# A change to a kernel

A Trainium2 kernel in raw Bass. Each change is traced through the code before it is run; then its result is given, and at the end why.

## The inputs

From the reference program:

~~~python
kernel_name = 'mk_conv_attn_hybrid_d2_conv_nhwc512_r2_f02397'
~~~

The reference program's inputs, by name, type and shape:

~~~text
x: float32 [8, 56, 56, 256]
L0_conv_W_u: float32 [512, 256]
L0_conv_b_u: float32 [512]
L0_conv_W_v: float32 [512, 256]
L0_conv_b_v: float32 [512]
L0_conv_W_o: float32 [256, 512]
L0_conv_b_o: float32 [256]
L0_conv_rpe_in_w: float32 [256, 2]
L0_conv_rpe_in_b: float32 [256]
L0_conv_rpe_h_w: float32 [3, 256, 256]
L0_conv_rpe_h_b: float32 [3, 256]
L0_conv_rpe_out_w: float32 [512, 256]
L0_conv_rpe_out_b: float32 [512]
L1_attn_W_qkv: float32 [768, 256]
L1_attn_W_proj: float32 [256, 256]
L1_attn_b_proj: float32 [256]
L1_ffn_fc1_w: float32 [1024, 256]
L1_ffn_fc1_b: float32 [1024]
L1_ffn_fc2_w: float32 [128, 1024]
L1_ffn_fc2_b: float32 [128]
~~~

## The kernel

This version passes the check below. Parts that the changes do not touch are left out, as marked.

~~~python
from contextlib import ExitStack
import numpy as np
import concourse.bass as bass
from concourse import mybir
F32 = mybir.dt.float32
F32R = mybir.dt.float32r
ACT = mybir.ActivationFunctionType
ALU = mybir.AluOpType
AX = mybir.AxisListType
BATCH, SIDE, CH = 8, 56, 256
TOKENS = SIDE * SIDE
WIDE = 512
# ... lines 13 to 17 left out
HALVES = CH // 128
CHUNK_ROWS = 8
CHUNK = CHUNK_ROWS * SIDE
CHUNKS = TOKENS // CHUNK
TILE = 2 * SIDE
TILES = CHUNK // TILE
GAP = 64
SPAN = GAP + SIDE
GROUP = 4
# ... lines 27 to 30 left out
HIDDEN = 1024
# ... lines 32 to 38 left out
def shape_constants():
# ... lines 40 to 86 left out
    interp = np.zeros((CH, CH // 2), np.float32)
# ... lines 88 to 93 left out
def product(nc, out, weights, data, start, stop):
    passes = [(0, 0), (0, 1), (1, 0)]
    for i, (a, b) in enumerate(passes):
        last = nc.tensor.matmul(out, weights[a], data[b], start=start and i == 0, stop=stop and i == len(passes) - 1)
    return last
# ... lines 99 to 108 left out
    def sb(self, name, shape, dtype=F32):
        return self.phase.enter_context(self.nc.sbuf_tensor(f"{self.tag}_{name}", shape, dtype))
    def ps(self, name, shape):
        return self.phase.enter_context(self.nc.psum_tensor(f"{self.tag}_{name}_ps", shape, F32))
    def sem(self, name):
        self.semaphores.append(self.nc.alloc_semaphore(name=f"{self.tag}_{name}"))
        return self.semaphores[-1]
def kernel_rows_phase(nc, d, gn_rows):
    PER_STEP = 5
    with Tools(nc, "kr") as T:
# ... lines 119 to 122 left out
        w_in = [T.sb(f"w_in_{part}", [6, CH], F32R) for part in ("high", "both")]
        w_h = [T.sb(f"w_h_{part}", [128, RPE_LAYERS, HALVES, CH], F32R) for part in ("high", "low")]
        w_out = [T.sb(f"w_out_{part}", [128, HALVES, WIDE], F32R) for part in ("high", "low")]
        bias_rows = [T.sb(f"bias_rows_{part}", [128, RPE_LAYERS, CH], F32R) for part in ("high", "both")]
# ... lines 127 to 129 left out
        ident = T.sb("ident", [128, 128])
# ... lines 131 to 136 left out
        rect = [[T.sb(f"rect{u}_{part}", [128, HALVES, RPE_CHUNK], F32R) for part in ("high", "low")] for u in range(2)]
# ... lines 138 to 162 left out
        stored = [T.sem(f"stored{u}") for u in range(2)]
# ... lines 164 to 186 left out
        with nc.Block() as block:
            @block.sync
            def _(sp):
# ... lines 190 to 221 left out
            def _(pool):
# ... lines 223 to 231 left out
            def _(pe):
# ... lines 233 to 354 left out
            def _(act):
# ... lines 356 to 399 left out
            def _(dve):
# ... lines 401 to 434 left out
                def low_parts(s, n):
# ... lines 436 to 519 left out
def columns_phase(nc, d):
    with Tools(nc, "co") as T:
        raw_fwd = T.sb("raw_fwd", [2 * SIDE, 2, POINTS])
        raw_taps = T.sb("raw_taps", [TAPS, 3, POINTS])
        parts = ("high", "low")
# ... lines 525 to 542 left out
        PAIRS = BATCH // 2
# ... lines 544 to 575 left out
        with nc.Block() as block:
            @block.sync
            def _(sp):
# ... lines 579 to 586 left out
                def step(k, i, more, more2):
                    for pair in range(PAIRS):
                        if more2 or (more and pair + LOW_AHEAD < PAIRS):
                            next_v(k, pair + LOW_AHEAD)
                        if pair == 1 and more2:
                            sp.wait_ge(low_taps, k + 2)
                            load_taps(sp, k, 2)
                        done(sp, y_ready, k * BATCH + 2 * pair + 1)
                        store_y(sp, k, pair)
# ... lines 596 to 606 left out
            def _(pe):
# ... lines 608 to 633 left out
                def step(k, i, more, more2):
                    for b in range(LAG, BATCH):
                        if b == BATCH // 2 + 1 and more:
                            spectrum(k + 1)
                        forward(k, b)
                        inverse(k, b - LAG)
                    for b in range(LAG):
                        if more:
                            forward(k + 1, b)
                        inverse(k, BATCH - LAG + b)
# ... lines 644 to 652 left out
            def _(act):
# ... lines 654 to 665 left out
                def step(k, i, more, more2):
                    for b in range(BATCH):
                        if b == 0 and more:
                            split_taps(k + 1)
                        if b == BATCH // 2 and more:
                            spectrum(k + 1, 1 - i)
                        ahead = pair_ahead(k, b, more, HIGH_AHEAD)
                        if ahead:
                            split_v(*ahead)
                        done(act, inv_mm, k * BATCH + b)
                        if b % 2 == 0:
                            act.wait_ge(y_stored[b // 2], k * 32)
                        nc.scalar.activation(y_out[:, b, :], y_ps[b % 2][:2 * SIDE, :], ACT.Copy).then_inc(y_ready, 1)
# ... lines 679 to 691 left out
            def _(dve):
# ... lines 693 to 726 left out
            def _(pool):
                pool.sem_inc(combined, SLOTS)
                def step(k, i, more, more2):
                    for b in range(BATCH):
                        pool.wait_ge(real_terms, k * BATCH + b + 1)
                        buffer_free(pool, inv_mm, k * BATCH + b)
                        nc.gpsimd.tensor_tensor(prod[b % 2][:, :WIDE], direct[b % 2][:, :WIDE], direct[b % 2][:, WIDE:],
                                                ALU.subtract).then_inc(real_ready, 1)
                        done(pool, multiplied, k * BATCH + b)
                        nc.gpsimd.tensor_tensor(prod[b % 2][:, WIDE:], cross[b % 2][:, :WIDE], cross[b % 2][:, WIDE:],
                                                ALU.add).then_inc(combined, 1)
# ... lines 738 to 741 left out
def project_phase(nc, d, gn_rows):
    with Tools(nc, "pr") as T:
        parts = ("high", "low")
# ... lines 745 to 748 left out
        ident = T.sb("ident", [128, 128])
# ... lines 750 to 765 left out
        loaded = [T.sem(f"loaded{j}") for j in range(GROUP)]
# ... lines 767 to 776 left out
        def all_steps(eng, step):
            with eng.Fori(0, GROUPS - 1) as s:
                for j in range(GROUP):
                    step(s, j, GROUP)
            for j in range(GROUP):
                step(GROUPS - 1, j, GROUP - 1 - j)
        def columns(j, width=1):
            return slice(j % GROUP * TILES, (j % GROUP + width) * TILES)
        with nc.Block() as block:
            @block.sync
            def _(sp):
                def load(s, j):
                    rows = d["x_rows"][GROUP * s + j]
                    for r in range(2):
                        sp.dma_start(x_in[j][r * GAP:r * GAP + SIDE, :, :], rows[r]).then_inc(loaded[j], 16)
# ... lines 792 to 808 left out
                def step(s, j, left):
                    if left >= GROUP:
                        sp.wait_ge(gx_ready, s * GROUP + j + 1)
                        load(s + 1, j)
                    if j % 2 == 0:
                        store_inv(s, j // 2)
                    store_rows(s, j)
# ... lines 816 to 820 left out
            def _(pool):
                for j in range(GROUP):
                    nc.gpsimd.memset(x_in[j][:], 0.0).then_inc(cleared, 1)
                def normalise(s, j):
                    n = s * GROUP + j
                    scale, shift = (gn_rows[:, n // CHUNKS, r * CH:(r + 1) * CH].unsqueeze(1).to_broadcast([128, TILES, CH])
                                    for r in range(2))
                    pool.wait_ge(loaded[j], s * 32 + 32)
                    if s:
                        pool.wait_ge(xt_mm, n + 1 - GROUP)
                        pool.wait_ge(squared, n + 1 - GROUP)
                    nc.gpsimd.tensor_tensor(gx[j][:], x_in[j][:], scale, ALU.mult).then_inc(scaled, 1)
                    pool.wait_ge(scaled, n)
                    if n == 1:
                        pool.wait_ge(gx_ready, 1)
                    nc.gpsimd.tensor_tensor(gx[j][:], gx[j][:], shift, ALU.add).then_inc(gx_ready, 1)
# ... lines 837 to 839 left out
            def _(pe):
                def front(s, j):
                    n = s * GROUP + j
                    pe.wait_ge(gx_ready, n + 1)
                    pe.wait_ge(low_x, n)
                    for h in range(HALVES):
                        for t in range(TILES):
                            last = nc.tensor.transpose(xt_ps[h][:, t * 128:t * 128 + SPAN],
                                                       gx[j % GROUP][:SPAN, t, h * 128:(h + 1) * 128], ident[:SPAN, :SPAN])
                    last.then_inc(xt_mm, 1)
# ... lines 850 to 866 left out
                def step(s, j, left):
                    if left:
                        front(s, j + 1)
                    for t in range(LAG, TILES):
                        project(s, j, t)
                    for t in range(LAG):
                        row_pass(s, j, t)
                    for t in range(LAG):
                        if left:
                            project(s, j + 1, t)
                    for t in range(LAG, TILES):
                        row_pass(s, j, t)
# ... lines 879 to 886 left out
            def _(act):
# ... lines 888 to 963 left out
            def _(dve):
# ... lines 965 to 973 left out
                def low_part(s, j):
                    dve.wait_ge(high_x, s * GROUP + j + 1)
                    high, low = x_t[j % 2]
                    for h in range(HALVES):
                        last = nc.vector.tensor_tensor(low[:, h, :, :], xt_ps[h][:].rearrange("p (t k) -> p t k", t=TILES)[:, :, :SPAN],
                                                       high[:, h, :, :].bitcast(F32), ALU.subtract)
                    last.then_inc(low_x, 1)
# ... lines 981 to 992 left out
                def step(s, j, left):
                    bias(s, j, 2)
                    if left:
                        low_part(s, j + 1)
                    bias(s, j, 3)
                    take_row(s, j, 0)
                    take_row(s, j, 1)
                    if j % 2 == 1 and left:
                        invert(s, (j + 1) // 2)
                    if left:
                        bias(s, j + 1, 0)
                        bias(s, j + 1, 1)
                    take_row(s, j, 2)
                    take_row(s, j, 3)
# ... lines 1007 to 1026 left out
def mix_phase(nc, d, gn_rows):
    with Tools(nc, "mx") as T:
        parts = ("high", "low")
# ... lines 1030 to 1035 left out
        ident = T.sb("ident", [128, 128])
# ... lines 1037 to 1068 left out
        PAIRS = BATCH * CHUNKS // 2
# ... lines 1070 to 1084 left out
        def all_steps(eng, step):
# ... lines 1086 to 1100 left out
        with nc.Block() as block:
            @block.sync
            def _(sp):
# ... lines 1104 to 1156 left out
            def _(pool):
# ... lines 1158 to 1161 left out
                def normalise(s, u):
                    g = s * 2 + u
                    scale, shift = (gn_rows[:TILE, g // CHUNKS, r * CH:(r + 1) * CH].unsqueeze(1).to_broadcast(each) for r in range(2))
                    pool.wait_ge(x_loaded[u], s * 16 + 16)
                    if s:
                        pool.wait_ge(resid_ready, g - 1)
                        pool.wait_ge(xt_mm, s * 4 + (u - 1) * 2)
                    nc.gpsimd.tensor_tensor(gx[u][:], x_in[u][:], scale, ALU.mult).then_inc(scaled_x, 1)
                    pool.wait_ge(scaled_x, g)
                    if g == 1:
                        pool.wait_ge(gx_ready, 1)
                    nc.gpsimd.tensor_tensor(gx[u][:], gx[u][:], shift, ALU.add).then_inc(gx_ready, 1)
# ... lines 1174 to 1197 left out
            def _(pe):
# ... lines 1199 to 1305 left out
            def _(act):
# ... lines 1307 to 1317 left out
                def take_mixed(s, u, t):
# ... lines 1319 to 1321 left out
                    nc.scalar.activation(mixed[t][0][:].rearrange("p c (r k) -> p c r k", r=2), in_rows(turn_ps[0][:]),
                                         ACT.Copy).then_inc(high_mixed, 1)
                def normalise(s, u, pair):
                    g = s * 2 + u
                    act.wait_ge(shift_ready, g + 1)
                    act.wait_ge(nt_mm, g * HALVES + 2)
                    once_past(act, n1_stored[u], s * 16)
                    for t in (2 * pair, 2 * pair + 1):
                        last = nc.scalar.activation(n1[u][:, t, :], t1[u][:, t, :], ACT.Identity, bias=shift[u][:, t:t + 1],
                                                    scale=inv[u][:, t:t + 1])
                    if pair == 1:
                        last.then_inc(n1_ready, 1)
                def take_norm(s, u):
                    act.wait_ge(nt_mm, (s * 2 + u) * HALVES + 5)
                    once_past(act, nt_stored[u], s * 16)
                    nc.scalar.activation(n1_t[u][:, 0, :], turn_ps[1][:, :CHUNK], ACT.Copy).then_inc(nt0_ready, 1)
# ... lines 1338 to 1346 left out
                def take_root(s, u):
# ... lines 1348 to 1350 left out
                    nc.scalar.activation(root[:], moments[:, :, 1], ACT.Sqrt, bias=eps[:]).then_inc(rooted, 1)
# ... lines 1352 to 1392 left out
                nc.scalar.activation(w_u[0][:], raw_u[:], ACT.Copy).then_inc(high_consts, 1)
# ... lines 1394 to 1396 left out
                nc.scalar.activation(w_o[0][:], raw_o[:], ACT.Copy).then_inc(high_consts, 1)
# ... lines 1398 to 1401 left out
                for u in range(2):
                    act.wait_ge(t1_stored[u], 16 * PAIRS)
                    act.wait_ge(nt_stored[u], 16 * PAIRS)
                    act.wait_ge(n1_stored[u], 16 * PAIRS)
            @block.vector
            def _(dve):
                def low_part_x(s, u, h):
                    dve.wait_ge(high_x, (s * 2 + u) * HALVES + h + 1)
                    nc.vector.tensor_tensor(x_t[u][1][:, h, :, :SIDE], turn_ps[1][:, :CHUNK].rearrange("p (r q) -> p r q", q=SIDE),
                                            x_t[u][0][:, h, :, :SIDE].bitcast(F32), ALU.subtract).then_inc(low_x, 1)
                def scale_gate(s, u, t):
# ... lines 1413 to 1417 left out
                    nc.vector.scalar_tensor_tensor(out=u_pre[t % 2][:], in0=u_ps[t % 2][:SPAN, :], scalar=inv_in[u][:SPAN, t:t + 1],
                                                   in1=u_bias[:SPAN, :], op0=ALU.mult, op1=ALU.add).then_inc(u_biased, 1)
                def mix(s, u, t):
# ... lines 1421 to 1424 left out
                    nc.vector.tensor_tensor(gated[t % 2][:], gate[t][:], y_ps[t % 2][:SPAN, :], ALU.mult).then_inc(gated_ready, 1)
                def low_part_mixed(s, u, t):
                    n = (s * 2 + u) * TILES + t
                    dve.wait_ge(high_mixed, n + 1)
                    nc.vector.tensor_tensor(mixed[t][1][:].rearrange("p c (r k) -> p c r k", r=2), in_rows(turn_ps[0][:]),
                                            mixed[t][0][:].bitcast(F32).rearrange("p c (r k) -> p c r k", r=2),
                                            ALU.subtract).then_inc(low_mixed, 1)
# ... lines 1432 to 1454 left out
                def invert(s, u):
                    g = s * 2 + u
                    dve.wait_ge(rooted, g + 1)
                    nc.vector.reciprocal(inv[u][:], root[:]).then_inc(inverted, 1)
                    dve.wait_ge(inverted, g + 1)
                    nc.vector.scalar_tensor_tensor(out=shift[u][:], in0=moments[:, :, 0], scalar=-1.0, in1=inv[u][:],
                                                   op0=ALU.mult, op1=ALU.mult).then_inc(shift_ready, 1)
                def take_norm(s, u):
                    dve.wait_ge(nt_mm, (s * 2 + u) * HALVES + 6)
                    once_past(dve, nt_stored[u], s * 16)
                    nc.vector.tensor_copy(n1_t[u][:, 1, :], turn_ps[1][:, :CHUNK]).then_inc(nt1_ready, 1)
# ... lines 1466 to 1510 left out
                nc.vector.tensor_tensor(gx[0][:], x_in[0][:], scale0, ALU.mult).then_inc(scaled0, 1)
# ... lines 1512 to 1518 left out
                nc.vector.tensor_tensor(w_u[1][:], raw_u[:], w_u[0][:].bitcast(F32), ALU.subtract).then_inc(low_consts, 1)
# ... lines 1520 to 1523 left out
                nc.vector.tensor_tensor(w_o[1][:], raw_o[:], w_o[0][:].bitcast(F32), ALU.subtract).then_inc(low_consts, 1)
                dve.wait_ge(consts_in, 16 * len(loads))
# ... lines 1526 to 1528 left out
def attention_phase(nc, d):
    with Tools(nc, "at") as T:
# ... lines 1531 to 1533 left out
        GROUP = 32
# ... lines 1535 to 1539 left out
        w_qk = [T.sb(f"w_qk_{part}", [128, HALVES, QK], F32R) for part in ("high", "low")]
# ... lines 1541 to 1543 left out
        ident = T.sb("ident", [128, 128])
# ... lines 1545 to 1549 left out
        n_t = [[T.sb(f"n_t{i}_{part}", [128, HALVES, CHUNK], F32R) for part in ("high", "low")] for i in range(2)]
# ... lines 1551 to 1553 left out
        part = [T.sb(f"part{i}", [128, BLOCKS, CHUNKS]) for i in range(2)]
# ... lines 1555 to 1561 left out
        rows = [T.sb(f"rows_{part}", [COMPACT, CHUNK], F32R) for part in ("high", "low")]
# ... lines 1563 to 1571 left out
        bank = [T.ps(f"bank{i}", [128, 512]) for i in range(8)]
# ... lines 1573 to 1612 left out
        def at_least(eng, sem, value):
            if not (isinstance(value, int) and value <= 0):
                eng.wait_ge(sem, value)
        def wait_link(eng, im, name):
            eng.wait_ge(link, im.b * LINKS + ALL_LINKS[name])
# ... lines 1618 to 1623 left out
        with nc.Block() as block:
            @block.sync
            def _(sp):
                sp.dma_start(raw_w, d["w_qkv"][:, :, :QK]).then_inc(raw_in, 16)
                sp.dma_start(raw_spread, d["spread"]).then_inc(raw_in, 16)
                def load(im, i):
                    at_least(sp, high_ready, im.b * CHUNKS + i - 1)
                    at_least(sp, low_ready, im.b * CHUNKS + i - 1)
                    sp.dma_start(n_raw[im.slot(i)][:], d["n1_t"][im.b * CHUNKS + i]).then_inc(n_loaded[im.slot(i)], 16)
                first = Image(0, 0)
                load(first, 0)
                load(first, 1)
                for tile, name in loads:
                    sp.dma_start(tile[:], d[name]).then_inc(consts_in, 16)
                sp.dma_start(w_v[:], d["w_qkv"][:, :, QK:]).then_inc(consts_in, 16)
# ... lines 1639 to 1642 left out
                def back(im, front, beyond):
# ... lines 1644 to 1672 left out
                    for j in range(CHUNKS):
                        sp.wait_ge(t2_ready, b * SUMS + (j + 1) * TILES // 2)
                        sp.dma_start(d["t2_tiles"][b * CHUNKS + j], t1[j % HELD][:]).then_inc(t2_stored[j % HELD], 16)
# ... lines 1676 to 1684 left out
            def _(pool):
                nc.gpsimd.memset(sel[:], 0.0).then_inc(cleared, 1)
                pool.wait_ge(consts_in, 16 * (len(loads) + 1))
                def back(im, front, beyond):
                    for j in range(CHUNKS):
                        pool.wait_ge(t1_loaded[j % HELD], (im.b * T1_USES[j % HELD] + j // HELD + 1) * 16)
                        nc.gpsimd.tensor_tensor(t1[j % HELD][:], t1[j % HELD][:],
                                                p_bias[:].unsqueeze(1).to_broadcast([TILE, TILES, CH]), ALU.add).then_inc(t1_biased, 1)
                over_images(pool, back)
            @block.tensor
            def _(pe):
                pe.wait_ge(split_consts, 3)
                def unit(im, u):
                    j, x = divmod(u, BLOCKS)
                    pe.wait_ge(low_ready, im.b * CHUNKS + j + 1)
# ... lines 1700 to 1817 left out
                pe.wait_ge(consts_in, 16 * (len(loads) + 1))
                over_images(pe, back)
            @block.scalar
            def _(act):
                act.wait_ge(raw_in, 16 * 2)
                nc.scalar.activation(w_qk[0][:], raw_w, ACT.Copy).then_inc(split_consts, 1)
                nc.scalar.activation(spread[:], raw_spread, ACT.Copy).then_inc(split_consts, 1)
                def high_part(im, i):
                    act.wait_ge(n_loaded[im.slot(i)], im.loads_of_slot(i) * 16)
                    at_least(act, qt_mm, im.b * UNITS + (i - 1) * BLOCKS)
                    nc.scalar.activation(n_t[im.slot(i)][0][:], n_raw[im.slot(i)][:], ACT.Copy).then_inc(high_ready, 1)
# ... lines 1829 to 1833 left out
                def back(im, front, beyond):
# ... lines 1835 to 1867 left out
                    nc.scalar.activation(kv_out[:].rearrange("p h c -> p (h c)"), kv_out_ps[:], ACT.Copy).then_inc(kv_out_ready, 1)
# ... lines 1869 to 1874 left out
                first = Image(0, 0)
# ... lines 1876 to 1888 left out
            def _(dve):
                dve.wait_ge(raw_in, 16 * 2)
                dve.wait_ge(split_consts, 1)
                nc.vector.tensor_tensor(w_qk[1][:], raw_w, w_qk[0][:].bitcast(F32), ALU.subtract).then_inc(split_consts, 1)
                def low_part(im, i):
                    dve.wait_ge(high_ready, im.b * CHUNKS + i + 1)
                    high, low = n_t[im.slot(i)]
                    nc.vector.tensor_tensor(low[:], n_raw[im.slot(i)][:], high[:].bitcast(F32), ALU.subtract).then_inc(low_ready, 1)
                def step(name, instruction):
                    instruction.then_inc(link, 1)
# ... lines 1899 to 1912 left out
                def back(im, front, beyond):
# ... lines 1914 to 1957 left out
                    def scale_keys(n):
# ... lines 1959 to 1962 left out
                        each = of_chunk.unsqueeze(3).to_broadcast([TILE, 2, HB, HEAD])
                        heads = "p (x h c) -> p x h c"
                        nc.vector.tensor_tensor(keys[n % KEYS][:].rearrange(heads, x=2, c=HEAD),
                                                key_ps[n % 2][:TILE, :CH].rearrange(heads, x=2, c=HEAD), each, ALU.mult
                                                ).then_inc(key_scaled, 1)
                    dve.wait_ge(turned, b + 1)
                    for n in range(NT):
# ... lines 1970 to 1972 left out
                        if n == 12:
                            dve.wait_ge(alloc_ready, b + 1)
                            step("factor", nc.vector.tensor_tensor(factor[:], inv_flow[:], alloc[:], ALU.mult))
# ... lines 1976 to 1982 left out
                    step("z_factor", nc.vector.tensor_scalar(z_factor[:], z_inv[:], TOKENS / V_SCALE, None, ALU.mult))
                    wait_link(dve, im, "z_factor")
                    dve.wait_ge(kv_mm, b + 1)
                    for h in range(HALVES):
                        last = nc.vector.scalar_tensor_tensor(out=kv[:, h, :], in0=kv_ps[:, h * 128:(h + 1) * 128],
                                                              scalar=z_factor[:, h:h + 1], in1=same_head[:],
                                                              op0=ALU.mult, op1=ALU.mult)
                    step("kv", last)
                    def take_update(j):
                        dve.wait_ge(fb_mm, b * CHUNKS + j + 1)
                        for h in range(HALVES):
                            if j >= 2:
                                dve.wait_ge(proj_mm, b * SUMS + (j - 1) * TILES // 2)
                            nc.vector.tensor_tensor(upd_t[j % 2][:, h, :], fb_ps[j % 2 * HALVES + h][:, :CHUNK],
                                                    qk[:, h, j * CHUNK:(j + 1) * CHUNK], ALU.mult).then_inc(upd_ready, 1)
# ... lines 1998 to 2011 left out
                                                    t1[j % HELD][:, 2 * pair:2 * pair + 2, :], ALU.add).then_inc(t2_ready, 1)
                    for j in range(CHUNKS):
                        take_update(j)
                        if beyond and j == 4:
                            low_part(ahead.after(), 0)
                        if j:
                            add_residual(j - 1)
                            if front and j == CHUNKS - 1:
                                sum_tokens(ahead)
                            measure(j - 1)
                    add_residual(CHUNKS - 1)
                    if beyond:
                        low_part(ahead.after(), 1)
                    measure(CHUNKS - 1)
                first = Image(0, 0)
                for i in range(CHUNKS):
                    low_part(first, i)
                low_part(first.after(), 0)
                low_part(first.after(), 1)
                dve.wait_ge(consts_in, 16 * (len(loads) + 1))
                dve.wait_ge(cleared, 1)
                sum_tokens(first)
                over_images(dve, back)
def ffn_phase(nc, d):
    with Tools(nc, "ff") as T:
        NB = HIDDEN // 128
# ... lines 2038 to 2207 stand in the diff
                even, odd = (stats[:, :, :, 3 * r:3 * r + 3].rearrange("p b n c -> p (b n) c") for r in range(2))
                nc.vector.tensor_tensor(mean2[:], even[:, :, 1], odd[:, :, 1], ALU.add).then_inc(halves_ready, 1)
                nc.vector.tensor_tensor(diff[:], even[:, :, 1], odd[:, :, 1], ALU.subtract).then_inc(halves_ready, 1)
                nc.vector.tensor_tensor(spread2[:], even[:, :, 2], odd[:, :, 2], ALU.add).then_inc(halves_ready, 1)
                dve.wait_ge(halves_ready, 3)
                nc.vector.scalar_tensor_tensor(out=square[:], in0=diff[:], scalar=0.25, in1=diff[:], op0=ALU.mult, op1=ALU.mult
                                               ).then_inc(square_ready, 1)
                dve.wait_ge(square_ready, 1)
                nc.vector.scalar_tensor_tensor(out=diff[:], in0=spread2[:], scalar=1.0 / CH, in1=square[:], op0=ALU.mult, op1=ALU.add
                                               ).then_inc(spread_ready, 1)
                dve.wait_ge(spread_ready, 1)
                nc.vector.tensor_scalar(var[:], diff[:], LN_EPS, None, ALU.add).then_inc(var_ready, 1)
                dve.wait_ge(rooted, 1)
                nc.vector.reciprocal(norms[:, :, 0], root[:]).then_inc(inverted, 1)
                dve.wait_ge(inverted, 1)
# ... lines 2223 to 2274 stand in the diff
    chunks = BATCH * CHUNKS
    scratch("kern_rows", (ROWS, TAPS_PAD, WIDE))
    scratch("inv_cols", (chunks // 2, 128, 2 * TILES))
    scratch("v_rows", (ROWS, BATCH, SIDE, WIDE))
    scratch("y_rows", (ROWS, BATCH, SIDE, WIDE))
    scratch("t1_tiles", (chunks, TILE, TILES, CH))
    scratch("n1_t", (chunks, 128, HALVES, CHUNK))
    scratch("n1_tok", (chunks, TILE, TILES, CH))
    scratch("t2_tiles", (chunks, TILE, TILES, CH))
    scratch("t2_stats", (BATCH, TILE, CHUNKS * TILES, 6))
    flat = "b i j c -> (b i j) c"
    d["x_tiles"] = d["x"].rearrange(flat).rearrange("(g t p) c -> g p t c", t=TILES, p=TILE)
    d["x_rows"] = d["x"].rearrange(flat).rearrange("(g t r p) c -> g r p t c", t=TILES, r=2, p=SIDE)
    d["out"] = d["result"].rearrange(flat).rearrange("(g t p) c -> g p t c", t=TILES, p=TILE)
    with nc.sbuf_tensor("gn_rows", [128, BATCH, 2 * CH], F32) as gn_rows:
        kernel_rows_phase(nc, d, gn_rows)
        project_phase(nc, d, gn_rows)
        columns_phase(nc, d)
        mix_phase(nc, d, gn_rows)
    attention_phase(nc, d)
    ffn_phase(nc, d)
def kernel(**inputs):
    import concourse.bacc as bacc
    from concourse.bass_utils import run_bass_kernel_spmd
    a = {k: np.asarray(v) for k, v in inputs.items()}
    def on_partitions(w):
# ... lines 2301 to 2306 left out
    arrays = {
# ... lines 2308 to 2317 left out
        "fc1": on_partitions(a[ffn + "fc1_w"].T), "fc1_bias": a[ffn + "fc1_b"].reshape(-1, 128).T,
        "fc2": on_partitions(a[ffn + "fc2_w"].T), "fc2_bias": a[ffn + "fc2_b"][:, None],
# ... lines 2320 to 2324 left out
    d["result"] = nc.dram_tensor("result", (BATCH, SIDE, SIDE, CH), F32, kind="ExternalOutput").ap()
    program(nc, d)
    return run_bass_kernel_spmd(nc, [arrays], core_ids=[0]).results[0]["result"]
~~~

## The check

Each version is built for the chip and then run in the instruction-level simulator with its race detector on. The run must end, and the outputs must be finite and agree with the reference within bounds. A version can fail by a data race, a semaphore race, a deadlock, NaN or inf, wrong values, a read of memory that it has not written, or a refusal by the build. The simulator fills memory that was never written with NaN and refuses most reads of bytes that still belong to an earlier tile.

## Change 1, to the kernel above

~~~diff
--- before.py
+++ after.py
@@ -2038,170 +2038,169 @@
         PAIRS_T = CHUNK // 2
         fc1_raw = T.sb("fc1_raw", [128, HALVES, HIDDEN])
         interp = T.sb("interp", [128, HALVES, 128])
-        fc1 = T.sb("fc1", [128, HIDDEN])
+        parts = ("high", "low")
+        fc1 = [T.sb(f"fc1_{part}", [128, HIDDEN], F32R) for part in parts]
         fc1_bias = T.sb("fc1_bias", [128, NB])
         fc2 = T.sb("fc2", [128, NB, 128])
         fc2_bias = T.sb("fc2_bias", [128, 1])
         pair_tok = T.sb("pair_tok", [TILE, SIDE])
         ident = T.sb("ident", [128, 128])
-        t2 = [T.sb(f"t2{u}", [TILE, TILES, CH]) for u in range(2)]
+        t2 = [[T.sb(f"t2{e}{u}", [TILE, TILES, CH]) for u in range(2)] for e in range(2)]
         NT = CHUNKS * TILES
         stats = T.sb("stats", [TILE, BATCH, NT, 6])
         mean2, diff, spread2, square, var, root = (T.sb(n, [TILE, BATCH * NT]) for n in (
             "mean2", "diff", "spread2", "square", "var", "root"))
         norms = T.sb("norms", [TILE, BATCH * NT, 2])
         norm = [T.sb(f"norm{u}", [TILE, TILES, 2]) for u in range(2)]
-        n2 = [T.sb(f"n2{u}", [TILE, TILES, CH]) for u in range(2)]
-        base = [T.sb(f"base{u}", [TILE, TILES, CH]) for u in range(2)]
+        n2 = [[T.sb(f"n2{e}{u}", [TILE, TILES, CH]) for u in range(2)] for e in range(2)]
+        base = [[T.sb(f"base{e}{u}", [TILE, TILES, CH]) for u in range(2)] for e in range(2)]
         sums = [T.sb(f"sums{u}", [TILE, TILES, CH // 2]) for u in range(2)]
-        low = [T.sb(f"low{u}", [128, PAIRS_T]) for u in range(2)]
-        hid = T.sb("hid", [128, NB, PAIRS_T])
-        change = T.sb("change", [128, CHUNK])
+        low = [T.sb(f"low{e}", [128, CHUNK]) for e in range(2)]
+        low_parts = [[T.sb(f"low{e}_{part}", [128, CHUNK], F32R) for part in parts] for e in range(2)]
+        hid = T.sb("hid", [128, NB, CHUNK])
+        change = T.sb("change", [128, 2, CHUNK])
         out = [T.sb(f"out{u}", [TILE, TILES, CH]) for u in range(2)]
         low_ps, new_ps = T.ps("low", [128, 512]), T.ps("new", [128, 512])
         FB = 4
         hid_ps = [T.ps(f"hid{i}", [128, 512]) for i in range(FB)]
         up_ps = [T.ps(f"up{i}", [128, 512]) for i in range(2)]
-        (consts_in, fc1_mm, fc1_ready, halves_ready, square_ready, spread_ready, var_ready, rooted, inverted, shift_ready, norm_ready, n2_ready, base_ready,
-         sums_ready, low_mm, low_ready, hid_mm, hid_ready, new_mm, change_ready, up_mm, out_ready) = (
-            T.sem(n) for n in ("consts_in", "fc1_mm", "fc1_ready", "halves_ready", "square_ready", "spread_ready", "var_ready", "rooted", "inverted",
-                               "shift_ready", "norm_ready", "n2_ready", "base_ready", "sums_ready", "low_mm", "low_ready",
-                               "hid_mm", "hid_ready", "new_mm", "change_ready", "up_mm", "out_ready"))
-        loaded, stored = ([T.sem(f"{n}{u}") for u in range(2)] for n in ("loaded", "stored"))
+        (consts_in, fc1_mm, fc1_high, fc1_ready, halves_ready, square_ready, spread_ready, var_ready, rooted, inverted, shift_ready,
+         norm_ready, n2_ready, base_ready, sums_ready, low_mm, low_high, low_copied, low_ready, hid_mm, hid_ready, new_mm,
+         change_ready, up_mm, out_ready) = (
+            T.sem(n) for n in ("consts_in", "fc1_mm", "fc1_high", "fc1_ready", "halves_ready", "square_ready", "spread_ready",
+                               "var_ready", "rooted", "inverted", "shift_ready", "norm_ready", "n2_ready", "base_ready",
+                               "sums_ready", "low_mm", "low_high", "low_copied", "low_ready", "hid_mm", "hid_ready", "new_mm",
+                               "change_ready", "up_mm", "out_ready"))
+        loaded = [[T.sem(f"loaded{e}{u}") for u in range(2)] for e in range(2)]
+        stored = [T.sem(f"stored{u}") for u in range(2)]
         PAIRS = BATCH * CHUNKS // 2
         first_loads = [(fc1_raw, "fc1"), (interp, "interp")]
         loads = [(pair_tok, "pair_tok"), (fc1_bias, "fc1_bias"), (fc2, "fc2"), (fc2_bias, "fc2_bias"), (ident, "ident")]
         stats_in, weights_in = T.sem("stats_in"), T.sem("weights_in")
-        def buffer_used(eng, sem, s, u):
-            if u or not (isinstance(s, int) and s == 0):
-                eng.wait_ge(sem, 2 * s + u - 1)
-        def all_steps(eng, front, step):
-            front(0, 0)
-            with eng.Fori(0, PAIRS - 1) as s:
-                step((s, 0), (s, 1))
-                step((s, 1), (s + 1, 0))
-            step((PAIRS - 1, 0), (PAIRS - 1, 1))
-            step((PAIRS - 1, 1), None)
+        def at_least(eng, sem, value):
+            if not (isinstance(value, int) and value <= 0):
+                eng.wait_ge(sem, value)
+        def all_steps(eng, step):
+            step(0, 0)
+            with eng.Fori(1, PAIRS // 2) as s:
+                step(s * 2 - 1, 1)
+                step(s * 2, 0)
+            step(PAIRS - 1, 1)
+        def first(q):
+            return isinstance(q, int) and q == 0
+        def last(q):
+            return isinstance(q, int) and q == PAIRS - 1
         with nc.Block() as block:
             @block.sync
             def _(sp):
+                def load(q, u):
+                    sp.dma_start(t2[q % 2][u][:], d["t2_tiles"][2 * q + u]).then_inc(loaded[q % 2][u], 16)
                 for b in range(BATCH):
                     sp.dma_start(stats[:, b], d["t2_stats"][b]).then_inc(stats_in, 16)
                 for tile, name in first_loads:
                     sp.dma_start(tile[:], d[name]).then_inc(weights_in, 16)
-                sp.dma_start(t2[0][:], d["t2_tiles"][0]).then_inc(loaded[0], 16)
+                for u in range(2):
+                    load(0, u)
                 for tile, name in loads:
                     sp.dma_start(tile[:], d[name]).then_inc(consts_in, 16)
-                sp.dma_start(t2[1][:], d["t2_tiles"][1]).then_inc(loaded[1], 16)
-                def store(s, u):
-                    sp.wait_ge(out_ready, 2 * (2 * s + u + 1))
-                    sp.dma_start(d["out"][2 * s + u], out[u][:]).then_inc(stored[u], 16)
-                def reload(s, u):
-                    sp.wait_ge(base_ready, s * 2 + u + 1)
-                    sp.dma_start(t2[u][:], d["t2_tiles"][(s + 1) * 2 + u]).then_inc(loaded[u], 16)
-                reload(0, 0)
-                with sp.Fori(0, PAIRS - 2) as s:
-                    reload(s, 1)
-                    store(s, 0)
-                    reload(s + 1, 0)
-                    store(s, 1)
-                reload(PAIRS - 2, 1)
-                store(PAIRS - 2, 0)
-                store(PAIRS - 2, 1)
                 for u in range(2):
-                    store(PAIRS - 1, u)
+                    load(1, u)
+                for q in range(PAIRS):
+                    if q + 2 < PAIRS:
+                        for u in range(2):
+                            sp.wait_ge(base_ready, 2 * q + u + 1)
+                            load(q + 2, u)
+                    for u in range(2):
+                        sp.wait_ge(out_ready, 2 * (2 * q + u + 1))
+                        sp.dma_start(d["out"][2 * q + u], out[u][:]).then_inc(stored[u], 16)
                 for u in range(2):
                     sp.wait_ge(stored[u], 16 * PAIRS)
             @block.gpsimd
             def _(pool):
-                def add(s, u):
-                    pool.wait_ge(n2_ready, s * 2 + u + 1)
-                    nc.gpsimd.tensor_tensor(base[u][:], t2[u][:], n2[u][:], ALU.add).then_inc(base_ready, 1)
-                add(0, 0)
-                add(0, 1)
-                with pool.Fori(0, PAIRS - 1) as s:
+                for q in range(PAIRS):
                     for u in range(2):
-                        pool.wait_ge(out_ready, 2 * (2 * s + u + 1))
-                        add(s + 1, u)
+                        pool.wait_ge(n2_ready, 2 * q + u + 1)
+                        if q >= 2:
+                            pool.wait_ge(out_ready, 2 * (2 * (q - 2) + u + 1))
+                        nc.gpsimd.tensor_tensor(base[q % 2][u][:], t2[q % 2][u][:], n2[q % 2][u][:], ALU.add).then_inc(base_ready, 1)
             @block.tensor
             def _(pe):
                 pe.wait_ge(weights_in, 16 * len(first_loads))
                 for i in range(2):
                     for h in range(HALVES):
-                        last = nc.tensor.matmul(up_ps[i][:], interp[:, h, :], fc1_raw[:, h, i * 512:(i + 1) * 512],
-                                                start=h == 0, stop=h == HALVES - 1)
-                    last.then_inc(fc1_mm, 1)
-                def hidden(s, u, m):
-                    nc.tensor.matmul(hid_ps[m % FB][:, :PAIRS_T], fc1[:, m * 128:(m + 1) * 128], low[u][:],
-                                     start=True, stop=True).then_inc(hid_mm, 1)
-                def first_hidden(s, u):
-                    pe.wait_ge(low_ready, 2 * s + u + 1)
+                        mm = nc.tensor.matmul(up_ps[i][:], interp[:, h, :], fc1_raw[:, h, i * 512:(i + 1) * 512],
+                                              start=h == 0, stop=h == HALVES - 1)
+                    mm.then_inc(fc1_mm, 1)
+                def hidden(e, m):
+                    product(nc, hid_ps[m % FB][:, :CHUNK], [w[:, m * 128:(m + 1) * 128] for w in fc1],
+                            [part[:] for part in low_parts[e]], start=True, stop=True).then_inc(hid_mm, 1)
+                def first_hidden(q, e):
+                    pe.wait_ge(low_ready, q + 1)
                     for m in range(FB):
-                        hidden(s, u, m)
-                def low_band(s, u):
-                    g = 2 * s + u
-                    pe.wait_ge(sums_ready, g + 1)
-                    pe.wait_ge(low_ready, g)
-                    for t in range(TILES):
-                        last = nc.tensor.matmul(low_ps[:, t * SIDE:(t + 1) * SIDE], sums[u][:, t, :], pair_tok[:],
-                                                start=True, stop=True)
-                    last.then_inc(low_mm, 1)
-                def front(s, u):
-                    low_band(s, u)
-                    first_hidden(s, u)
-                def step(now, after):
-                    s, u = now
-                    g = 2 * s + u
+                        hidden(e, m)
+                def low_band(q):
+                    pe.wait_ge(sums_ready, 2 * q + 2)
+                    at_least(pe, low_ready, q)
+                    at_least(pe, low_copied, q)
+                    for u in range(2):
+                        for t in range(TILES):
+                            mm = nc.tensor.matmul(low_ps[:, u * PAIRS_T + t * SIDE:u * PAIRS_T + (t + 1) * SIDE], sums[u][:, t, :],
+                                                  pair_tok[:], start=True, stop=True)
+                    mm.then_inc(low_mm, 1)
+                def step(q, e):
                     def second(m):
-                        pe.wait_ge(hid_ready, g * NB + m + 1)
+                        pe.wait_ge(hid_ready, q * NB + (m + 1))
                         if m == 0:
-                            pe.wait_ge(change_ready, g)
-                        last = nc.tensor.matmul(new_ps[:, :PAIRS_T], fc2[:, m, :], hid[:, m, :], start=m == 0, stop=m == NB - 1)
+                            at_least(pe, change_ready, q)
+                        mm = nc.tensor.matmul(new_ps[:, :CHUNK], fc2[:, m, :], hid[:, m, :], start=m == 0, stop=m == NB - 1)
                         if m == NB - 1:
-                            last.then_inc(new_mm, 1)
+                            mm.then_inc(new_mm, 1)
                     for m in range(FB, NB):
-                        second(m - FB)
-                        hidden(s, u, m)
-                    if after:
-                        low_band(*after)
-                    for m in range(NB - FB, NB):
+                        pe.wait_ge(hid_ready, q * NB + (m - FB + 1))
+                        hidden(e, m)
+                    for m in range(FB):
                         second(m)
-                    if after:
-                        first_hidden(*after)
-                    pe.wait_ge(change_ready, g + 1)
-                    pe.wait_ge(out_ready, 2 * g)
-                    for t in range(TILES):
-                        last = nc.tensor.transpose(up_ps[u][:TILE, t * 128:(t + 1) * 128], change[:, t * TILE:(t + 1) * TILE],
-                                                   ident[:])
-                    last.then_inc(up_mm, 1)
+                    if not last(q):
+                        low_band(q + 1)
+                    for m in range(FB, NB):
+                        second(m)
+                    if not last(q):
+                        first_hidden(q + 1, 1 - e)
+                    pe.wait_ge(change_ready, q + 1)
+                    at_least(pe, out_ready, q * 4)
+                    for u in range(2):
+                        for t in range(TILES):
+                            mm = nc.tensor.transpose(up_ps[u][:TILE, t * 128:(t + 1) * 128], change[:, u, t * TILE:(t + 1) * TILE],
+                                                     ident[:])
+                    mm.then_inc(up_mm, 1)
                 pe.wait_ge(consts_in, 16 * len(loads))
                 pe.wait_ge(fc1_ready, 2)
-                all_steps(pe, front, step)
+                low_band(0)
+                first_hidden(0, 0)
+                all_steps(pe, step)
             @block.scalar
             def _(act):
                 act.wait_ge(var_ready, 1)
                 nc.scalar.activation(root[:], var[:], ACT.Sqrt).then_inc(rooted, 1)
                 for i in range(2):
                     act.wait_ge(fc1_mm, i + 1)
-                    nc.scalar.activation(fc1[:, i * 512:(i + 1) * 512], up_ps[i][:], ACT.Copy).then_inc(fc1_ready, 1)
+                    nc.scalar.activation(fc1[0][:, i * 512:(i + 1) * 512], up_ps[i][:], ACT.Copy).then_inc(fc1_high, 1)
                 act.wait_ge(consts_in, 16 * len(loads))
-                def take_low(s, u):
-                    act.wait_ge(low_mm, 2 * s + u + 1)
-                    buffer_used(act, change_ready, s, u)
-                    nc.scalar.activation(low[u][:], low_ps[:, :PAIRS_T], ACT.Copy).then_inc(low_ready, 1)
-                def front(s, u):
-                    take_low(s, u)
-                def step(now, after):
-                    s, u = now
-                    g = 2 * s + u
-                    act.wait_ge(new_mm, g)
+                def take_low(q, e):
+                    act.wait_ge(low_mm, q + 1)
+                    at_least(act, change_ready, q - 1)
+                    nc.scalar.activation(low[e][:], low_ps[:, :CHUNK], ACT.Copy).then_inc(low_copied, 1)
+                    nc.scalar.activation(low_parts[e][0][:], low_ps[:, :CHUNK], ACT.Copy).then_inc(low_high, 1)
+                def step(q, e):
+                    at_least(act, new_mm, q)
                     for m in range(NB):
-                        act.wait_ge(hid_mm, g * NB + m + 1)
-                        nc.scalar.activation(hid[:, m, :], hid_ps[m % FB][:, :PAIRS_T], ACT.Gelu,
+                        act.wait_ge(hid_mm, q * NB + (m + 1))
+                        nc.scalar.activation(hid[:, m, :], hid_ps[m % FB][:, :CHUNK], ACT.Gelu,
                                              bias=fc1_bias[:, m:m + 1]).then_inc(hid_ready, 1)
-                    if after:
-                        take_low(*after)
-                all_steps(act, front, step)
+                    if not last(q):
+                        take_low(q + 1, 1 - e)
+                take_low(0, 0)
+                all_steps(act, step)
             @block.vector
             def _(dve):
                 dve.wait_ge(stats_in, 16 * BATCH)
@@ -2223,52 +2222,63 @@
                 nc.vector.scalar_tensor_tensor(out=norms[:, :, 1], in0=mean2[:], scalar=-0.5, in1=norms[:, :, 0], op0=ALU.mult,
                                                op1=ALU.mult).then_inc(shift_ready, 1)
                 dve.wait_ge(shift_ready, 1)
-                def normalise(s, u):
-                    g = 2 * s + u
-                    buffer_used(dve, n2_ready, s, u)
-                    nc.vector.tensor_copy(norm[u][:], norms[:, bass.ds(g * TILES, TILES), :]).then_inc(norm_ready, 1)
-                    dve.wait_ge(norm_ready, g + 1)
-                    dve.wait_ge(loaded[u], s * 16 + 16)
-                    buffer_used(dve, base_ready, s, u)
+                def normalise(q, e, u):
+                    at_least(dve, n2_ready, q * 2 + (u - 1))
+                    nc.vector.tensor_copy(norm[u][:], norms[:, bass.ds((q * 2 + u) * TILES, TILES), :]).then_inc(norm_ready, 1)
+                    dve.wait_ge(norm_ready, q * 2 + (u + 1))
+                    dve.wait_ge(loaded[e][u], q * 8 + (16 - 8 * e))
+                    at_least(dve, base_ready, q * 2 + (u - 3))
                     for t in range(TILES):
-                        last = nc.vector.tensor_scalar(n2[u][:, t, :], t2[u][:, t, :], norm[u][:, t, 0:1], norm[u][:, t, 1:2],
-                                                       ALU.mult, ALU.add)
-                    last.then_inc(n2_ready, 1)
-                    dve.wait_ge(n2_ready, g + 1)
-                    buffer_used(dve, low_mm, s, u)
-                    pair = n2[u][:].rearrange("p t (c r) -> p (t c) r", r=2)
+                        op = nc.vector.tensor_scalar(n2[e][u][:, t, :], t2[e][u][:, t, :], norm[u][:, t, 0:1], norm[u][:, t, 1:2],
+                                                     ALU.mult, ALU.add)
+                    op.then_inc(n2_ready, 1)
+                    dve.wait_ge(n2_ready, q * 2 + (u + 1))
+                    at_least(dve, low_mm, q)
+                    pair = n2[e][u][:].rearrange("p t (c r) -> p (t c) r", r=2)
                     nc.vector.tensor_tensor(sums[u][:].rearrange("p t c -> p (t c)"), pair[:, :, 0], pair[:, :, 1], ALU.add
                                             ).then_inc(sums_ready, 1)
-                def step(now, later):
-                    s, u = now
-                    g = 2 * s + u
-                    if later:
-                        normalise(*later)
-                    dve.wait_ge(new_mm, g + 1)
-                    dve.wait_ge(up_mm, g)
-                    twice = [128, PAIRS_T, 2]
-                    nc.vector.scalar_tensor_tensor(out=change[:].rearrange("p (t r) -> p t r", r=2),
-                                                   in0=new_ps[:, :PAIRS_T].unsqueeze(2).to_broadcast(twice), scalar=fc2_bias[:, 0:1],
-                                                   in1=low[u][:].unsqueeze(2).to_broadcast(twice), op0=ALU.add, op1=ALU.subtract
-                                                   ).then_inc(change_ready, 1)
-                    dve.wait_ge(base_ready, g + 1)
-                    dve.wait_ge(stored[u], s * 16)
+                def low_part(q, e):
+                    dve.wait_ge(low_high, q + 1)
+                    nc.vector.tensor_tensor(low_parts[e][1][:], low_ps[:, :CHUNK], low_parts[e][0][:].bitcast(F32), ALU.subtract
+                                            ).then_inc(low_ready, 1)
+                def finish(q, e, u):
+                    dve.wait_ge(base_ready, q * 2 + (u + 1))
+                    at_least(dve, stored[u], q * 16)
+                    dve.wait_ge(up_mm, q + 1)
                     for pair in range(TILES // 2):
-                        dve.wait_ge(up_mm, g + 1)
                         each = [TILE, CH, 2]
                         nc.vector.scalar_tensor_tensor(
                             out=out[u][:, 2 * pair:2 * pair + 2, :].rearrange("p t (c r) -> p (t c) r", r=2),
                             in0=up_ps[u][:TILE, pair * CH:(pair + 1) * CH].unsqueeze(2).to_broadcast(each), scalar=0.5,
-                            in1=base[u][:, 2 * pair:2 * pair + 2, :].rearrange("p t (c r) -> p (t c) r", r=2),
+                            in1=base[e][u][:, 2 * pair:2 * pair + 2, :].rearrange("p t (c r) -> p (t c) r", r=2),
                             op0=ALU.mult, op1=ALU.add).then_inc(out_ready, 1)
-                normalise(0, 0)
-                normalise(0, 1)
+                def step(q, e):
+                    for u in range(2):
+                        if not last(q):
+                            normalise(q + 1, 1 - e, u)
+                        if not first(q):
+                            finish(q - 1, 1 - e, u)
+                    if not last(q):
+                        low_part(q + 1, 1 - e)
+                    dve.wait_ge(new_mm, q + 1)
+                    at_least(dve, up_mm, q)
+                    dve.wait_ge(low_copied, q + 1)
+                    twice = [128, CHUNK, 2]
+                    nc.vector.scalar_tensor_tensor(out=change[:].rearrange("p u (t r) -> p (u t) r", r=2),
+                                                   in0=new_ps[:, :CHUNK].unsqueeze(2).to_broadcast(twice), scalar=fc2_bias[:, 0:1],
+                                                   in1=low[e][:].unsqueeze(2).to_broadcast(twice), op0=ALU.add, op1=ALU.subtract
+                                                   ).then_inc(change_ready, 1)
+                normalise(0, 0, 0)
+                normalise(0, 0, 1)
+                for i in range(2):
+                    dve.wait_ge(fc1_high, i + 1)
+                    nc.vector.tensor_tensor(fc1[1][:, i * 512:(i + 1) * 512], up_ps[i][:], fc1[0][:, i * 512:(i + 1) * 512].bitcast(F32),
+                                            ALU.subtract).then_inc(fc1_ready, 1)
+                low_part(0, 0)
                 dve.wait_ge(consts_in, 16 * len(loads))
-                with dve.Fori(0, PAIRS - 1) as s:
-                    for u in range(2):
-                        step((s, u), (s + 1, u))
-                for u in range(2):
-                    step((PAIRS - 1, u), None)
+                all_steps(dve, step)
+                finish(PAIRS - 1, 1, 0)
+                finish(PAIRS - 1, 1, 1)
 def program(nc, d):
     def scratch(name, shape):
         d[name] = nc.dram_tensor(name, shape, F32, kind="Internal").ap()
~~~

### Trace

1. The hunks, in order.
   - Tiles: `fc1` becomes two F32R halves. `t2`, `n2` and `base` become `[e][u]`. `low` doubles to CHUNK columns, `low_parts` is new, and `hid` and `change` double.
   - Semaphores: `fc1_high`, `low_high`, `low_copied` and a 2×2 `loaded` are added. `buffer_used` becomes `at_least`, and `all_steps` now walks pairs q.
   - Sync: unrolled, with loads two pairs ahead.
   - Pool: unrolled, writing `base[q % 2][u]`.
   - Tensor: `hidden` uses `product`, `low_band` covers two chunks, and there is one `up_mm` per pair.
   - Scalar: `fc1` high half, and two copies of `low_ps`.
   - Vector: low halves, with `finish` delayed by one pair.

2. Numbers. CHUNK=448, TILE=112, TILES=4, PAIRS_T=224, CHUNKS=7, PAIRS=28, NB=8. SBUF bytes per partition:
   - Weights, constants and ident: 22276.
   - t2: 16384. Stats group and norms: 12608. n2 and base: 32768. sums: 4096.
   - low and its parts: 10752. hid: 14336. change: 3584. out: 8192.
   - Total 124996, far under 208 KiB. PSUM has low, new, four hid and two up: eight banks. A row of 448 fp32 takes 1792 bytes, inside one 2 KiB bank.

3. Names. Tensors are `low0`, `low0_high` and `low_ps`, all distinct. Tensor `fc1_high` and semaphore `fc1_high` get the same string, but they come from different calls, `sbuf_tensor` and `alloc_semaphore`. No printed line makes these share a namespace, so a small doubt remains. `last` is now a function. The matmul loops use `mm` and `normalise` uses `op`, so nothing shadows it; the `last` inside `product` is local.

4. Loop cover. `step(0, 0)`, then s=1..13 gives q=1,2 … 25,26, then `step(27, 1)`. Odd q has e=1, so e=q%2 throughout. Symbolic q makes `first` and `last` false, which is right for 1..26. The dynamic slice for q+1=27, u=1 starts at 55·4=220 and ends at 224, the size of `norms`.

5. Loads. The wait is `q * 8 + (16 - 8 * e)`: q=0 gives 16, q=1 gives 16, q=2 gives 32, q=27 gives 224=14·16. Can two DMAs share one count? `load(q + 2, u)` waits `base_ready >= 2q+u+1`. That add waited n2_ready, and n2 waited for the earlier load, so the earlier DMA has its full 16. The same chain covers both readers of `t2`.

6. `n2` and `base`. `normalise` waits `base_ready >= 2q+u-3`, exactly the add of (q-2,u). Pool waits `out_ready >= 2 * (2 * (q - 2) + u + 1)`, both halves of `finish(q-2,u)`. `norm[u]` is rewritten after n2_ready 2q+u-1, which is (q-1,u). The new norm is read after its own `norm_ready`, and `sums` reads n2 after n2_ready.

7. `sums`. The rewrite for q waits `low_mm >= q`, so low_band(q-1) has completed. `low_band(q)` waits `sums_ready >= 2q+2`, both chunks. Its columns u·224+t·56 cover 0..447.

8. `low_ps`. Scalar reads it twice and Vector once. Are ScalarE and VectorE ever in the bank together? `low_part` waits `low_high`, which rides on the second activation; the Trainium skill's TensorE page calls the ScalarE queue strict FIFO, so the first copy has gone through too. TensorE's rewrite waits both `low_ready >= q` and `low_copied >= q`. No overlap remains.

9. `low` and `low_parts` reuse. `take_low(q)` waits `change_ready >= q-1`, the change of q-2 and last reader of `low[e]`. High parts from q-2 were read by hidden(q-2). `take_low(q)` has waited `low_mm >= q+1`, from a matmul issued later on TensorE, and the Trainium skill's TensorE page says matmuls complete in program order. The low half is written behind `low_high`, so it inherits that.

10. `fc1`. Scalar writes half i and increments `fc1_high`; Vector waits i+1, reads `up_ps[i]` and increments `fc1_ready`; TensorE waits 2. The wait covers both halves and the first transposes into `up_ps`. `product` returns its third matmul, so `hid_mm` rises once per m. Both operands are F32R and each bank holds one group.

11. hid banks. hidden(m=4) waits `hid_ready >= 8q+1`, which frees bank 0; m=7 waits 8q+4. first_hidden(q+1) follows second(7), which waited 8q+8. Gelu for q rewrites `hid` after `new_mm >= q`. `new_ps` restarts at m=0 after `change_ready >= q`.

12. `change` and `up_ps`. `change` is [128,2,448]; merging (u t) has strides 448 and 2 with 224 items, so it is regular and gives [448,2]. Its rewrite waits `up_mm >= q`. The transposes wait `change_ready >= q+1` and `out_ready >= 4q`, so finish(q-1) is done with both banks. `finish` waits `up_mm >= q+1`, its own base and `stored[u] >= 16q`.

13. Is there a cycle at start? Vector's normalise(0) needs stats, the root and t2 only. TensorE's fc1 matmuls need weights only, so fc1_high and fc1_ready reach 2. low_band(0), take_low(0), low_part(0) and first_hidden(0) follow. Vector's step(0) needs loaded[1][0]>=16 (issued before any Sync wait) and low_mm>=1.

14. Middle trip q=5. Vector's normalise(6,0) needs load 6, issued in Sync iteration 4 after base(4) and after the waits for out(3). finish(3) ran in Vector step 4. finish(4) needs up_mm 5, the end of TensorE step 4, whose needs (change 5, out 16) were met in Vector step 4. low_part(6) needs take_low(6): eight gelus of 5, low_band(6) and change_ready 5. low_band(6) needs sums 14, already issued on Vector. TensorE's second(4..7) needs nothing more from Vector, so new_mm 6 arrives. No cycle.

15. End. step(27,1) skips normalise and low_part and finishes 26 with e=0. Two `finish` calls for 27 use e=1 and need up_mm 28. Sync makes 28 stores per u, reaching 448=16·28.

16. Operand legality and values. Each Vector tensor_tensor has one PSUM input. The three F32R passes drop only low×low. `change` subtracts the plain F32 copy `low[e]`. Constants are waited for by TensorE, Scalar and Vector before use.

17. Forecast. Nothing traced fails. The riskiest access is TensorE's rewrite of `low_ps` after three reads, closed by `at_least(pe, low_ready, q)` with `at_least(pe, low_copied, q)`. Residual risk is the shared `fc1_high` string. A pass is expected.

Verdict before the run: it passes the check (chance of passing: 86 in 100).

### Result

The version passed the check. It also gave the right result on a Trainium2 chip.

## Why change 1 passed

A near version failed with a data race:

~~~text
PsumBankConflict: PSUM bank conflict (core 0): DVE READ(ff_low_ps) and the earlier Activation READ(ff_low_ps) both use PSUM bank 0, partitions 0-31, and nothing orders them: the earlier instruction is Activation instruction #3677 and engine DVE is only synchronized with Activation instructions through #3676.
Prior Instruction I-19614 : ACT Activation out=[dt.float32@ff_low0_set:[[448, 128], [1, 448]]] in=[dt.float32@ff_low_ps_set:[[512, 128], [1, 448]], 0, 1, 0] func=ActivationFunctionType.Copy  update:S[ff_low_copied]++1
[cut]
~~~

From that version to this one:

~~~diff
--- before.py
+++ after.py
@@ -2189,7 +2189,7 @@
                 def take_low(q, e):
                     act.wait_ge(low_mm, q + 1)
-                    nc.scalar.activation(low_parts[e][0][:], low_ps[:, :CHUNK], ACT.Copy).then_inc(low_high, 1)
                     at_least(act, change_ready, q - 1)
                     nc.scalar.activation(low[e][:], low_ps[:, :CHUNK], ACT.Copy).then_inc(low_copied, 1)
+                    nc.scalar.activation(low_parts[e][0][:], low_ps[:, :CHUNK], ACT.Copy).then_inc(low_high, 1)
                 def step(q, e):
                     at_least(act, new_mm, q)
~~~

The easiest place to break is the bank of `low_ps`. Scalar reads it twice in `take_low`, and Vector reads it in `low_part` after only `dve.wait_ge(low_high, q + 1)`. Here the activation that increments `low_high` is the second of the two. ScalarE's queue is strict FIFO by the Trainium skill's TensorE page, so that count also covers the earlier copy into `low[e]`.

The near version had the order reversed: the `low_high` activation came first, then `at_least(act, change_ready, q - 1)`, then the `low_copied` copy. Vector could start its subtraction while the copy was still reading. The message names that pair: DVE READ(ff_low_ps) against Activation #3677, which updates `ff_low_copied`, with DVE synchronized only through #3676, likely the `low_high` activation.

The deciding rule is in the Trainium skill's PSUM page and in the message: two engines in one bank and quadrant must be ordered, reads against reads included. `low_copied` is awaited by Vector only later, before `change`, too late for `low_part`.

TensorE's rewrite is closed by `at_least(pe, low_ready, q)` and `at_least(pe, low_copied, q)`.

The trace in hindsight. Step 8 decided it: `low_part` waits `low_high`, which "rides on the second activation", so both Scalar reads are covered. This is the very place where the near version fails, although step 17 ranked TensorE's rewrite as riskier.

Step 16 is false in "Each Vector tensor_tensor has one PSUM input": the one that writes `sums` takes both inputs from `n2`, in SBUF, so it has none. The legality limit of at most one PSUM tensor input still holds.

The recounted totals agree: 124996 bytes, load count 224, `norms` end 224, stores 448. The result settles step 3's doubt about the tensor and semaphore both called `fc1_high`: the version was built and ran.

To carry over. When two engines read one PSUM bank and one of them reads it several times, check that the other engine's wait covers the last of those reads, not merely the one whose result it needs.
